# A change to a kernel

A Trainium2 kernel in raw Bass for eight cores. Each change is traced through the code before it is run; then its result is given, and at the end why.

## The inputs

From the reference program:

~~~python
kernel_name = 'mk_seq_preln_d1_jaxref_1024_af4056'
def setup_inputs(seed: int = 0):
    np.random.seed(seed)
    _w = jnp.asarray
    def _L0_attn_setup():
        import jax, jax.numpy as jnp
        import numpy as np
        import math
        HIDDEN = 1024
        HEADS = 16
        HEAD = HIDDEN // HEADS
        B, N = (2, 2048)
        NEG_INF = -10000.0
        key = jax.random.key(seed)
        k1, k2, k3, k4, k5 = jax.random.split(key, 5)
        s = 1.0 / math.sqrt(HIDDEN)
        return {'encodings': jax.random.normal(k1, (B, N, HIDDEN), dtype=jnp.float32), 'attn_w': jax.random.uniform(k2, (3 * HIDDEN, HIDDEN), minval=-s, maxval=s, dtype=jnp.float32), 'attn_b': jax.random.uniform(k3, (3 * HIDDEN,), minval=-s, maxval=s, dtype=jnp.float32), 'out_w': jax.random.uniform(k4, (HIDDEN, HIDDEN), minval=-s, maxval=s, dtype=jnp.float32), 'out_b': jax.random.uniform(k5, (HIDDEN,), minval=-s, maxval=s, dtype=jnp.float32)}
    _L0_attn_in = _L0_attn_setup()
    def _L0_ffn_setup():
        import jax, jax.numpy as jnp
        import numpy as np
        D_MODEL = 1024
        M = 64
        INNER = 16
        key = jax.random.key(seed)
        ks = jax.random.split(key, 9)
        def init(k, shape, fan_in):
            bound = 1.0 / np.sqrt(fan_in)
            return jax.random.uniform(k, shape, jnp.float32, -bound, bound)
        x = jax.random.normal(ks[0], (16, 4096, D_MODEL), dtype=jnp.float32)
        Win = init(ks[1], (D_MODEL, M), D_MODEL)
        bin_ = init(ks[2], (M,), D_MODEL)
        W1 = init(ks[3], (M, INNER), 1)
        b1 = init(ks[4], (M, INNER), 1)
        W2 = init(ks[5], (M, INNER), INNER)
        b2 = init(ks[6], (M,), INNER)
        Wout = init(ks[7], (M, D_MODEL), M)
        bout = init(ks[8], (D_MODEL,), M)
        return {'x': x, 'Win': Win, 'bin_': bin_, 'W1': W1, 'b1': b1, 'W2': W2, 'b2': b2, 'Wout': Wout, 'bout': bout}
    _L0_ffn_in = _L0_ffn_setup()
    _d = {
        "L0_attn_encodings": _L0_attn_in["encodings"],
        "L0_attn_attn_w": _L0_attn_in["attn_w"],
        "L0_attn_attn_b": _L0_attn_in["attn_b"],
        "L0_attn_out_w": _L0_attn_in["out_w"],
        "L0_attn_out_b": _L0_attn_in["out_b"],
        "L0_ffn_Win": _L0_ffn_in["Win"],
        "L0_ffn_bin_": _L0_ffn_in["bin_"],
        "L0_ffn_W1": _L0_ffn_in["W1"],
        "L0_ffn_b1": _L0_ffn_in["b1"],
        "L0_ffn_W2": _L0_ffn_in["W2"],
        "L0_ffn_b2": _L0_ffn_in["b2"],
        "L0_ffn_Wout": _L0_ffn_in["Wout"],
        "L0_ffn_bout": _L0_ffn_in["bout"],
    }
    _x0 = _d["L0_attn_encodings"]
    _d["L0_attn_encodings"] = jax.random.normal(jax.random.fold_in(jax.random.key(seed), 1), (32, 2048, 1024), dtype=_x0.dtype)
    del _x0
    return _d
~~~

## The kernel

This version passes the check below. Parts that the changes do not touch are left out, as marked.

~~~python
import numpy as np
import ml_dtypes
import concourse.bass as bass
import concourse.mybir as mybir
from concourse.bass_utils import run_bass_kernel_spmd
from contextlib import ExitStack
from collections import namedtuple
F32 = mybir.dt.float32
BF16 = mybir.dt.bfloat16
AF = mybir.ActivationFunctionType
ALU = mybir.AluOpType
NSEQ = 4
T = 2048
D = 1024
NH = 16
NP = 8
NG = 4
QB = 512
Step = namedtuple("Step", "kind i a b c0 c1")
PSF_KINDS = ("QK", "V", "OP", "SC", "FC", "WO", "BR")
def rounds_of(i):
    nkt = 4 * (i % NG + 1)
    return [(i, h, k0, k0 == 0, k0 + 4 == nkt) for h in range(NH) for k0 in range(0, nkt, 4)]
def slot_place(diag, j):
    if not diag:
        return (0, 0, 512), (512, 0, 512)
    return ((0, 0, 512), (512, 128, 384)) if j == 0 else ((256, 256, 256), (512, 384, 128))
def tokens(i, nst):
    epi, nx = i - 1, i + 1
    has_n, has_e = nx < nst, 0 <= epi < nst
    C, H = [], []
    def chain(kind, st, a=0, b=0, side=()):
        C.append((kind, st, a, b, 0, list(side)))
    def after(n, *side):
        C[min(n, len(C) - 1)][5].extend(side)
    if i == 0:
        for u in (1, 2, 3):
            for k in range(2):
                chain("QK", 0, u, k)
        for t in range(4):
            chain("V", 0, t, 1)
        for u in (4, 5, 6, 7):
            for k in range(2):
                chain("QK", 0, u, k)
        lead = len(C)
    elif i < nst:
        for t in range(4):
            chain("V", i, t, 1)
        for k in range(2):
            chain("QK", i, 7, k)
        lead = len(C)
    else:
        lead = 0
    op0 = len(C)
    if has_e:
        for t in range(4):
            for r in range(2):
                chain("OP", epi, t, r)
    if has_n:
        for u in range(3):
            for k in range(2):
                chain("QK", nx, u, k)
    if has_n:
        for t in range(2):
            chain("V", nx, t, 0)
    sc = len(C)
    if has_e:
        chain("SC", epi)
    if has_n:
        for t in range(2, 4):
            chain("V", nx, t, 0)
        for k in range(2):
            chain("QK", nx, 3, k)
    if has_e:
        chain("FC", epi)
        for t in range(4):
            for r in range(2):
                H.append(("WO", epi, t, r, len(C) + (t if has_n else 0), []))
    if has_n:
        for u in range(4, 7):
            for k in range(2):
                chain("QK", nx, u, k)
    if i == 0:
        for r in range(2):
            chain("BR", 0, r, 0)
    def first_half(st, at):
        after(at, ("LS", st, 0, 0), ("LS", st, 0, 1))
        after(at + 2, ("LR", st, 0, 0))
        after(at + 3, ("LN", st, 0, 0), ("LX", st, 2, 0))
        after(at + 4, ("LN", st, 0, 1), ("LX", st, 3, 0))
    if has_n:
# ... lines 92 to 98 left out
        for t in (2, 3):
            after(lead + 2 if has_e else lead - 1, ("LN", nx, 0, t), ("T1", nx, t, 0))
        if nx + 1 < nst:
            after(lead + 5, ("LX", nx + 1, 0, 0), ("LX", nx + 1, 1, 0))
            first_half(nx + 1, len(C) - 6)
    if has_e:
        for t in range(4):
            after((1, 2, lead, lead + 1)[t] if has_n else 0, ("LXR", epi, t, 0))
            for h in range(2):
                after(max(lead - 1, 0) + 2 * t + h if has_n else 0, ("XB", epi, t, h))
            after(op0 + 2 * t + 1, ("LS", epi, 1, t))
        after(op0 + 5, ("LR", epi, 1, 0))
        after(op0 + 6, ("LN", epi, 1, 0), ("T2", epi, 0, 0), ("LN", epi, 1, 1), ("T2", epi, 1, 0))
        after(min(op0 + 9, sc - 1), ("LR", epi, 1, 1))
        after(min(op0 + 10, sc - 1), ("LN", epi, 1, 2), ("T2", epi, 2, 0), ("LN", epi, 1, 3), ("T2", epi, 3, 0))
        for j in range(8):
            after(sc + (j // 2 if has_n else 0), ("RE", epi, j, 0))
    return C, H
PART = 2
MM_US = 0.216
SLOTS = (2, 2, 2, 2)
EVEN = (1, 1, 0.5, 0.5)
def round_us(r):
    even = EVEN[r[0] % NG]
    if r[4]:
        return 0.576, 10 * 0.029, 1.20 + even * 0.642
    return 0.688, 16 * 0.029, 1.842
def plan(nst):
    out = []
    def add(kind, i, a=0, b=0, c0=0, c1=8):
        out.append(Step(kind, i, a, b, c0, c1))
    def put(tok, c0=0, c1=8):
        kind, st, a, b, _, side = tok
        add(kind, st, a, b, c0, c1)
        if c1 == 8:
            for k in side:
                add(*k)
# ... lines 136 to 153 left out
    for i in range(nst + 1):
        C, H = tokens(i, nst)
# ... lines 156 to 161 left out
        def take_short():
            nonlocal nh, spent
            if nh < len(H) and H[nh][4] <= nc_:
                put(H[nh])
                nh += 1
                spent += MM_US
                return True
            return False
        def take_part():
            nonlocal nc_, at, spent
            if nc_ >= len(C):
                return False
            put(C[nc_], at, at + PART)
            spent += PART * MM_US
            at += PART
            if at == 8:
                nc_, at = nc_ + 1, 0
            return True
# ... lines 180 to 204 left out
class Waiter:
    def __init__(self, engine):
        self.engine = engine
        self.seen = {}
    def wait_ge(self, sem, value):
        if value > self.seen.get(sem.num, 0):
            self.engine.wait_ge(sem, value)
            self.seen[sem.num] = value
def build_program(nseq=NSEQ):
    nc = bass.Bass(target_bir_lowering=False, dynamic_dma_scratch_size=2048)
    def din(name, shape, dt=F32):
        return nc.dram_tensor(name, shape, dt, kind="ExternalInput").ap()
    x_h = din("x", [nseq, T, D])
    out_h = nc.dram_tensor("out", [nseq, T, D], F32, kind="ExternalOutput").ap()
    wqk_h = din("wqk_p", [NP, 128, 2048])
    wv_h = din("wv_r", [2, 128, 4096])
    ow_h = din("ow_r", [2, 128, 4096])
    bqk_h = din("bqk", [128, 16])
    bv_h = din("bv_t", [128, 8])
    ob_h = din("ob_row", [1, D])
    win_h = din("win2", [D, 128])
# ... lines 226 to 229 left out
    fmat_h = din("fmat", [D, 64])
    wout_h = din("wout_aug", [65, D])
    tril_h = din("tril", [128, 128], BF16)
    nst = nseq * NG
    steps = plan(nst)
    rounds = [r for i in range(nst) for r in rounds_of(i)]
    with ExitStack() as st:
        def sb(name, shape, dt):
            return st.enter_context(nc.sbuf_tensor(name, shape, dt))
        s_wqk = sb("s_wqk", [128, NP * 2048], BF16)
        s_wv = sb("s_wv", [128, 2 * 4096], BF16)
        s_ow = sb("s_ow", [128, 2 * 4096], BF16)
        s_win = sb("s_win", [128, 8 * 128], BF16)
        s_fmat = sb("s_fmat", [128, 8 * 64], BF16)
        s_wout = sb("s_wout", [65, 1024], BF16)
        s_k = sb("s_k", [128, NP * T], BF16)
        s_v = sb("s_v", [128, 16 * NH * 65], BF16)
        s_q = sb("s_q", [128, NP * QB], BF16)
        s_qx = sb("s_qx", [128, NP * QB], BF16)
        s_kst = [sb(f"s_kst{k}", [128, QB], BF16) for k in range(2)]
        s_xlnT = sb("s_xlnT", [128, 8 * QB], BF16)
        s_ct = [sb(f"s_ct{i}", [128, 8 * QB], BF16) for i in range(2)]
        s_probs = [sb(f"s_probs{i}", [128, 1024], BF16) for i in range(4)]
        s_xl = [sb(f"s_xl{i}", [128, 1024], F32) for i in range(2)]
        s_xr = [sb(f"s_xr{i}", [128, 1024], F32) for i in range(4)]
        s_xln = [[sb(f"s_xln{i}{k}", [128, 1024], BF16) for k in range(2)] for i in range(2)]
        s_combn = [sb(f"s_combn{k}", [128, 512], BF16) for k in range(2)]
        s_g = sb("s_g", [65, 512], BF16)
        s_s = s_xln[1][1][:, :].bitcast(F32)
        s_ob = sb("s_ob", [128, 1024], BF16)
        s_tril = sb("s_tril", [128, 128], BF16)
        s_bqk = sb("s_bqk", [128, 16], F32)
        s_w1 = sb("s_w1", [128, 8], F32)
        s_b1 = sb("s_b1", [128, 8], F32)
        s_bin = sb("s_bin", [128, 1], F32)
        s_b2 = sb("s_b2", [64, 1], F32)
        s_eps = sb("s_eps", [128, 1], F32)
        s_st = [sb(f"s_st{i}", [128, 48], F32) for i in range(2)]
        s_mv = [sb(f"s_mv{i}", [128, 8], F32) for i in range(2)]
        s_rs = [sb(f"s_rs{i}", [128, 4], F32) for i in range(2)]
        s_rc = [sb(f"s_rc{k}", [128, 4], F32) for k in range(2)]
        psS = st.enter_context(nc.psum_tensor("psS", [128, 3072], F32))
        psO = st.enter_context(nc.psum_tensor("psO", [128, 512], F32))
        psF0 = st.enter_context(nc.psum_tensor("psF", [128, 512], F32))
        psF = [psF0[:, :], psS[:, 2048:2560], psS[:, 2560:3072]]
        ones = s_xr[0][:, 512:1024].bitcast(BF16)
        bvb = s_xr[0][:, :].bitcast(BF16)
        obr = s_xr[1][:, :].bitcast(BF16)
        bank, nth, ended, used = {}, {}, [-3, -2, -1], [0, 0, 0]
        slot, after_exp, after_chain, chain_exp = {}, {}, {}, {}
        slot_used, slot_exp = [-3, -2, -1], [0, 0, 0]
        third, open_ = False, set()
        for pos, s in enumerate(steps):
            if s.kind == "S":
                third = SLOTS[s.i % NG] == 3
                for j in range(2):
                    ring = [k for k in range(3) if k < 2 or (third and not open_ & {1, 2})]
                    k = min(ring, key=lambda r: slot_used[r])
                    slot[s.a, j], after_exp[s.a, j] = k, slot_exp[k]
                    after_chain[s.a, j] = used[1:] if k == 2 else (0, 0)
                    slot_used[k], slot_exp[k] = 2 * pos + j, 2 * s.a + j + 1
            elif s.kind in PSF_KINDS:
                key = s[:4]
                if s.c0 == 0:
                    f = min([b for b in range(1 if third else 3) if b not in open_], key=lambda b: ended[b])
                    bank[key], nth[key] = f, used[f]
                    chain_exp[key] = slot_exp[2] if f else 0
                    used[f] += 1
                    open_.add(f)
                if s.c1 == 8:
                    ended[bank[key]] = pos
                    open_.discard(bank[key])
        masks_before, m_ = [], 0
        for r in rounds:
            masks_before.append(m_)
            m_ += 2 if r[4] else 0
        def on_act(s):
            return s.kind in ("QK", "V") and s.i % NG in (1, 2) and s.i > 0
        def sem(name):
            return st.enter_context(nc.semaphore(name))
        full = [sem(f"psF{f}_full") for f in range(3)]
        free = [sem(f"psF{f}_free") for f in range(3)]
        scored, expd, masked = sem("scored"), sem("expd"), sem("masked")
        attended, recipd, normed = sem("attended"), sem("recipd"), sem("normed")
        stat = [sem(f"stat{k}") for k in range(2)]
        mean = [sem(f"mean{k}") for k in range(2)]
        lnd = [sem(f"lnvar{k}") for k in range(2)]
        rstd = [sem(f"rstd{k}") for k in range(2)]
        xlnd = [sem(f"xln{k}") for k in range(2)]
        relud, biased = sem("relud"), sem("biased")
        xt_in = [sem(f"xlnT_from{k}") for k in range(2)]
        x2t_in = [sem(f"x2lnT_from{k}") for k in range(2)]
        ct_in = [sem(f"ct_from{k}") for k in range(2)]
        q_in = [sem(f"q_from{k}") for k in range(2)]
        k_in = [sem(f"k_from{k}") for k in range(2)]
        consts, init = sem("consts_in"), sem("init_done")
        ld_xl = [sem(f"xl{t}_in") for t in range(2)]
        ld_xr = [sem(f"xr{t}_in") for t in range(4)]
        stored = [sem(f"out{t}_stored") for t in range(4)]
        ld_wqk = [sem(f"wqk{u}_in") for u in range(NP)]
        ld_wv = [sem(f"wv{r}_in") for r in range(2)]
        ld_ow = [sem(f"ow{r}_in") for r in range(2)]
        ld_ffn, ld_row = sem("ffn_in"), sem("bias_rows_in")
        blk = st.enter_context(nc.Block())
        def tok0(i):
            return divmod(i, NG)[0], divmod(i, NG)[1] * QB
        def token_cols(buf, t):
            return buf[:, :].rearrange("p (c t) -> p c t", c=8)[:, :, t * 128:(t + 1) * 128]
        def psum_ready(w, key):
            w.wait_ge(full[bank[key]], nth[key] + 1)
        def out_of_psum(w, key):
            w.wait_ge(free[bank[key]], nth[key] + 1)
        def x_source(i, t):
            return (s_xr[t], ld_xr[t], 16) if i == 0 and t >= 2 else (
                s_xl[t % 2], ld_xl[t % 2], 16 * (1 if i == 0 else 2 * i + t // 2))
        def sync(e):
            w = Waiter(e)
            for s in steps:
# ... lines 348 to 356 left out
                elif s.kind == "LXR":
# ... lines 358 to 365 left out
                    sq, o = tok0(i)
                    e.dma_start(s_xr[t][:, :], x_h[sq, o + t * 128:o + (t + 1) * 128, :]).then_inc(ld_xr[t], 16)
                elif s.kind == "T1":
                    w.wait_ge(xlnd[0], 4 * i + t + 1)
                    if i:
                        for q in range(4):
                            psum_ready(w, ("V", i - 1, q, 1))
                        for k in range(2):
                            psum_ready(w, ("QK", i - 1, 7, k))
                    e.dma_start_transpose(token_cols(s_xlnT, t), s_xln[0][t % 2][:, :]).then_inc(xt_in[t % 2], 16)
                elif s.kind == "T2":
                    w.wait_ge(xlnd[1], 4 * i + t + 1)
                    for r in range(2):
                        psum_ready(w, ("OP", i, t, r))
                    e.dma_start_transpose(token_cols(s_ct[i % 2], t),
                                          s_xln[1][t % 2][:, :]).then_inc(x2t_in[t % 2], 16)
                elif s.kind == "CT":
                    unit = i * NP + t
# ... lines 384 to 389 left out
                elif s.kind == "QK" and s.c1 == 8:
                    u = s.a
                    out_of_psum(w, s[:4])
                    if s.b:
                        src = s_kst[u % 2][:, :].rearrange("p (m e t) -> p m e t", m=2, e=2)
                        o = u * T + (i % NG) * QB
                        dst = s_k[:, o:o + QB].rearrange("p (m h t) -> p m h t", m=2, h=2)
                        for hd in range(2):
                            for par in range(2):
                                e.dma_start(dst[64 * par:64 * par + 64, :, hd, :],
                                            src[64 * hd:64 * hd + 64, :, par, :]).then_inc(k_in[u % 2], 16)
                    else:
                        c = slice(u * QB, (u + 1) * QB)
                        e.dma_start(s_qx[0:64, c], s_q[64:128, c]).then_inc(q_in[u % 2], 16)
                        e.dma_start(s_qx[64:128, c], s_q[0:64, c]).then_inc(q_in[u % 2], 16)
                elif s.kind == "WO" and s.b == 1:
                    out_of_psum(w, ("WO", i, t, 0))
                    out_of_psum(w, ("WO", i, t, 1))
                    sq, o = tok0(i)
                    e.dma_start(out_h[sq, o + t * 128:o + (t + 1) * 128, :], s_xr[t][:, :]).then_inc(stored[t], 16)
            for t in range(4):
                w.wait_ge(stored[t], 16 * nst)
        def tensor(e):
            w = Waiter(e)
            def chain(s, f, lhs, rhs, rows=128):
                for c in range(s.c0, s.c1):
                    mm = e.matmul(psF[f][0:rows, :], lhs(c), rhs(c), start=c == 0, stop=c == 7,
                                  skip_group_check=True)
                    if c == 7:
                        mm.then_inc(full[f], 1)
            for s in steps:
                i, a, b = s.i, s.a, s.b
                if s.kind in PSF_KINDS:
                    key = s[:4]
                    f = bank[key]
                    if s.c0 == 0:
                        if nth[key]:
                            w.wait_ge(free[f], nth[key])
                        if chain_exp[key]:
                            w.wait_ge(expd, chain_exp[key])
                if s.kind == "S":
                    _, h, k0, _, diag = rounds[a]
                    u, hd = divmod(h, 2)
                    w.wait_ge(q_in[u % 2], 32 * (4 * i + u // 2 + 1))
                    w.wait_ge(k_in[u % 2], 64 * (4 * i + u // 2 + 1))
                    for j in range(2):
                        if after_exp[a, j]:
                            w.wait_ge(expd, after_exp[a, j])
                        for k in range(2):
                            if after_chain[a, j][k]:
                                w.wait_ge(free[k + 1], after_chain[a, j][k])
                        ko = u * T + (k0 + 2 * j + hd) * 128
                        for half in range(2):
                            col, q0, nq = slot_place(diag, j)[half]
# ... lines 444 to 446 left out
                            mm = e.matmul(psS[:, o:o + nq], s_k[lo:lo + 64, ko:ko + 128],
                                          q[lo:lo + 64, u * QB + q0:u * QB + q0 + nq],
                                          start=True, stop=True, skip_group_check=True)
                        mm.then_inc(scored, 1)
                elif s.kind == "A":
                    _, h, k0, first, last = rounds[a]
                    head = i * NH + h
                    if first:
                        w.wait_ge(init, 1)
                        if head:
                            w.wait_ge(normed, head)
                        for t in range(4):
                            out_of_psum(w, ("V", i, t, h // 8))
                    for j in range(2):
# ... lines 461 to 464 left out
                        P = s_probs[(a % 2) * 2 + j]
                        for half in range(2):
                            kt = k0 + 2 * j + half
                            col, q0, _ = slot_place(last, j)[half]
                            for t in range(q0 // 128, 4):
                                o = col + t * 128 - q0
                                mm = e.matmul(psO[:, t * 65:(t + 1) * 65], P[:, o:o + 128],
                                              s_v[:, (kt * NH + h) * 65:(kt * NH + h + 1) * 65],
                                              start=first and j == 0 and half == 0 and t == 0,
                                              stop=last and j == 1 and half == 1, skip_group_check=True)
                    mm.then_inc(attended, 1)
                elif s.kind == "QK":
                    if i == 0 and s.c0 == 0:
                        w.wait_ge(ld_wqk[a], 16)
                    for k in range(2):
                        w.wait_ge(xt_in[k], 32 * (i + 1))
                    o = a * 2048 + b * 128
                    chain(s, f, lambda c: s_wqk[:, o + c * 256:o + c * 256 + 128],
                          lambda c: s_xlnT[:, c * QB:(c + 1) * QB])
                elif s.kind == "V":
                    if i == 0 and s.c0 == 0:
                        w.wait_ge(ld_wv[b], 16)
                    w.wait_ge(xt_in[a % 2], 32 * i + 16 * (a // 2 + 1))
                    chain(s, f, lambda c: s_xlnT[:, c * QB + a * 128:c * QB + (a + 1) * 128],
                          lambda c: s_wv[:, b * 4096 + c * 512:b * 4096 + (c + 1) * 512])
                elif s.kind == "OP":
                    for k in range(2):
                        w.wait_ge(ct_in[k], 64 * (i + 1))
                    ct = s_ct[i % 2]
                    chain(s, f, lambda c: ct[:, c * QB + a * 128:c * QB + (a + 1) * 128],
                          lambda c: s_ow[:, b * 4096 + c * 512:b * 4096 + (c + 1) * 512])
                elif s.kind == "SC":
                    for k in range(2):
                        w.wait_ge(x2t_in[k], 32 * (i + 1))
                    w.wait_ge(ld_ffn, 48)
                    ct = s_ct[i % 2]
                    chain(s, f, lambda c: s_win[:, c * 128:(c + 1) * 128],
                          lambda c: ct[:, c * QB:(c + 1) * QB])
                elif s.kind == "FC":
                    w.wait_ge(relud, 8 * (i + 1))
                    ct = s_ct[i % 2]
                    chain(s, f, lambda c: s_fmat[:, c * 64:(c + 1) * 64],
                          lambda c: ct[:, c * QB:(c + 1) * QB], rows=64)
                elif s.kind == "WO":
                    out_of_psum(w, ("FC", i, 0, 0))
                    e.matmul(psF[f], s_g[0:65, a * 128:(a + 1) * 128], s_wout[0:65, b * 512:(b + 1) * 512],
                             start=True, stop=True, skip_group_check=True).then_inc(full[f], 1)
                elif s.kind == "BR":
                    w.wait_ge(ld_ow[a], 16)
                    w.wait_ge(ld_row, 32)
                    w.wait_ge(init, 1)
                    for c in range(s.c0, s.c1):
                        e.matmul(psF[f], bvb[:, c:c + 1].broadcast_to([128, 128]),
                                 s_ow[:, a * 4096 + c * 512:a * 4096 + (c + 1) * 512],
                                 start=c == 0, stop=False, skip_group_check=True)
                    if s.c1 == 8:
                        e.matmul(psF[f], ones[0:1, 0:128], obr[0:1, a * 512:(a + 1) * 512],
                                 start=False, stop=True, skip_group_check=True).then_inc(full[f], 1)
        def evacuate(e, w, s):
            i, a, b = s.i, s.a, s.b
            key = s[:4]
            f = bank[key]
            act = on_act(s)
            if s.kind == "QK":
                dst = s_kst[a % 2][:, :] if b else s_q[:, a * QB:(a + 1) * QB]
                if b and 4 * i + a // 2:
                    w.wait_ge(k_in[a % 2], 64 * (4 * i + a // 2))
                bias = s_bqk[:, a + 8 * b:a + 8 * b + 1]
                w.wait_ge(consts, 16 * 6)
                psum_ready(w, key)
                if act:
                    e.activation(dst, psF[f], AF.Identity, bias=bias).then_inc(free[f], 1)
                else:
                    e.tensor_scalar(dst, psF[f], bias, None, ALU.add).then_inc(free[f], 1)
                return
            tt = (i % NG) * 4 + a
            dst = s_v[:, (tt * NH + 8 * b) * 65:(tt * NH + 8 * b + 8) * 65].rearrange(
                "p (h l) -> p h l", l=65)[:, :, 0:64]
            src = psF[f].rearrange("p (h l) -> p h l", l=64)
            psum_ready(w, key)
            if act:
                e.copy(dst, src).then_inc(free[f], 1)
            else:
                e.tensor_copy(dst, src).then_inc(free[f], 1)
        def vector(e):
            w = Waiter(e)
            e.memset(s_eps[:, :], 1e-5)
            e.memset(s_g[64:65, :], 1.0)
            e.memset(ones[0:1, 0:128], 1.0)
            e.memset(s_v[:, :].rearrange("p (t l) -> p t l", l=65)[:, :, 64:65], 1.0).then_inc(init, 1)
            nstat = [0, 0]
            for s in steps:
# ... lines 557 to 573 left out
                elif s.kind == "LS":
# ... lines 575 to 579 left out
                    for h in range(2):
                        if a:
                            out_of_psum(w, ("OP", i, b, h))
                        e.bn_stats(s_st[a][:, b * 12 + h * 6:b * 12 + h * 6 + 6],
                                   src[:, h * 512:(h + 1) * 512]).then_inc(stat[a], 1)
                        nstat[a] += 1
                    w.wait_ge(stat[a], nstat[a])
                    e.bn_aggr(s_mv[a][:, b * 2:b * 2 + 2], s_st[a][:, b * 12:b * 12 + 12]).then_inc(mean[a], 1)
                elif s.kind == "LN":
# ... lines 589 to 591 left out
                    if a and i:
                        w.wait_ge(relud, 8 * i)
                    if i or b >= 2:
                        w.wait_ge(done, 32 * i + 16 * (b // 2))
# ... lines 596 to 603 left out
                elif s.kind in ("QK", "V"):
                    if not on_act(s):
                        evacuate(e, w, s)
                elif s.kind == "OP" or s.kind == "WO":
                    xr = s_xr[a][:, b * 512:(b + 1) * 512]
                    w.wait_ge(biased, 8 * i + 2 * a + b + 1)
                    psum_ready(w, key)
                    e.tensor_tensor(xr, psF[bank[key]], xr, ALU.add).then_inc(free[bank[key]], 1)
                elif s.kind == "SC":
                    if i:
                        w.wait_ge(relud, 8 * i)
                    w.wait_ge(consts, 16 * 6)
                    psum_ready(w, key)
                    e.tensor_scalar(s_s, psF[bank[key]], s_bin[:, 0:1], None,
                                    ALU.add).then_inc(free[bank[key]], 1)
                elif s.kind == "FC":
                    if i:
                        psum_ready(w, ("WO", i - 1, 3, 1))
                        psum_ready(w, ("WO", i - 1, 3, 0))
                    psum_ready(w, key)
                    e.tensor_scalar(s_g[0:64, :], psF[bank[key]][0:64, :], s_b2[:, 0:1], None,
                                    ALU.add).then_inc(free[bank[key]], 1)
                elif s.kind == "BR":
                    psum_ready(w, key)
                    e.tensor_copy(s_ob[:, a * 512:(a + 1) * 512],
                                  psF[bank[key]]).then_inc(free[bank[key]], 1)
        def scalar(e):
            w = Waiter(e)
            for dst, src in ((s_tril, tril_h), (s_bqk, bqk_h), (s_w1, w1_h), (s_b1, b1_h), (s_bin, bin_h),
                             (s_b2, b2_h)):
                e.dma_start(dst[:, :], src).then_inc(consts, 16)
            for s in steps:
                i, a, b = s.i, s.a, s.b
                if s.kind == "S":
                    diag = rounds[a][4]
                    for j in range(2):
                        c0, c1 = (0, 1024) if not diag else (0, 896) if j == 0 else (256, 640)
                        if a >= 2:
                            w.wait_ge(attended, a - 1)
                        w.wait_ge(scored, 2 * a + j + 1)
                        o = slot[a, j] * 1024
                        e.activation(s_probs[(a % 2) * 2 + j][:, c0:c1], psS[:, o + c0:o + c1], AF.Exp, bias=0.0,
                                     scale=0.125).then_inc(expd, 1)
                elif s.kind == "LR":
                    w.wait_ge(init, 1)
                    w.wait_ge(mean[a], 4 * i + 2 * b + 2)
                    var = s_mv[a][:, b * 4:b * 4 + 4].rearrange("p (j k) -> p j k", k=2)[:, :, 1:2]
                    rs = s_rs[a][:, 2 * b:2 * b + 2]
                    e.activation(rs.unsqueeze(2), var, AF.Ln, bias=s_eps[:, 0:1]).then_inc(lnd[a], 1)
                    w.wait_ge(lnd[a], 2 * i + b + 1)
                    e.activation(rs, rs, AF.Exp, scale=-0.5).then_inc(rstd[a], 1)
                elif s.kind == "RE":
                    out_of_psum(w, ("SC", i, 0, 0))
                    w.wait_ge(consts, 16 * 6)
                    e.activation(s_ct[i % 2][:, a * QB:(a + 1) * QB], s_s, AF.Relu,
                                 bias=s_b1[:, a:a + 1], scale=s_w1[:, a:a + 1]).then_inc(relud, 1)
                elif s.kind in ("QK", "V") and s.c1 == 8 and on_act(s):
                    evacuate(e, w, s)
        def gpsimd(e):
            w = Waiter(e)
            def wqk(u):
                e.dma_start(s_wqk[:, u * 2048:(u + 1) * 2048], wqk_h[u]).then_inc(ld_wqk[u], 16)
            def wv(r):
                e.dma_start(s_wv[:, r * 4096:(r + 1) * 4096], wv_h[r]).then_inc(ld_wv[r], 16)
            wqk(0)
            wv(0)
            for k in range(2):
                w.wait_ge(xt_in[k], 32)
            for u in range(1, 4):
                wqk(u)
            wv(1)
            for u in range(4, 8):
                wqk(u)
            for r in range(2):
                e.dma_start(s_ow[:, r * 4096:(r + 1) * 4096], ow_h[r]).then_inc(ld_ow[r], 16)
            e.dma_start(s_win[:, :].rearrange("p (c f) -> p c f", c=8),
                        win_h.rearrange("(c p) f -> p c f", c=8)).then_inc(ld_ffn, 16)
            e.dma_start(s_fmat[:, :].rearrange("p (c f) -> p c f", c=8),
                        fmat_h.rearrange("(c p) f -> p c f", c=8)).then_inc(ld_ffn, 16)
            e.dma_start(s_wout[:, :], wout_h).then_inc(ld_ffn, 16)
            e.dma_start(bvb[:, 0:8], bv_h).then_inc(ld_row, 16)
            e.dma_start(obr[0:1, 0:1024], ob_h).then_inc(ld_row, 16)
            w.wait_ge(consts, 16 * 6)
            for s in steps:
                i, a, b = s.i, s.a, s.b
                if s.kind == "S":
                    if not rounds[a][4]:
                        continue
                    for j in range(2):
                        c0, step = (0, 512) if j == 0 else (256, 256)
                        dg = s_probs[(a % 2) * 2 + j][:, c0:c0 + 2 * step].rearrange(
                            "p (h c) -> p h c", h=2)[:, :, 0:128]
                        tri = s_tril[:, :].unsqueeze(1).broadcast_to([128, 2, 128])
                        w.wait_ge(expd, 2 * a + j + 1)
                        e.tensor_tensor(dg, dg, tri, ALU.mult).then_inc(masked, 1)
                elif s.kind == "XB":
                    for r in range(2):
                        out_of_psum(w, ("BR", 0, r, 0))
                    w.wait_ge(ld_xr[a], 16 * (i + 1 + (a >= 2)))
                    c = slice(b * 512, (b + 1) * 512)
                    e.tensor_tensor(s_xr[a][:, c], s_xr[a][:, c], s_ob[:, c], ALU.add).then_inc(biased, 1)
        blk.sync(sync)
# ... lines 706 to 731 left out
    def by_half(w):
        return np.ascontiguousarray(
            w.reshape(8, 128, 2, 512).transpose(2, 1, 0, 3).reshape(2, 128, 4096))
    bqk = np.ascontiguousarray(
        np.concatenate([ab[q_rows].reshape(8, 128), ab[k_rows].reshape(8, 128)], axis=0).T)
    def halves(w):
        return np.ascontiguousarray(
            np.concatenate([w[:, 0::2], w[:, 1::2]], axis=0).astype(np.float32))
# ... lines 740 to 742 left out
        for par in range(2):
# ... lines 744 to 758 left out
def kernel(**inputs):
    x = np.asarray(inputs["L0_attn_encodings"])
    shared = prep_inputs(inputs)
    nc = build_program(NSEQ)
    in_maps = []
    for core in range(8):
        m = dict(shared)
        m["x"] = np.ascontiguousarray(x[core * NSEQ:(core + 1) * NSEQ])
        in_maps.append(m)
    res = run_bass_kernel_spmd(nc, in_maps, core_ids=list(range(8)))
    return np.concatenate([r["out"] for r in res.results], axis=0)
~~~

## The check

Each version is built for the chip and then run in the instruction-level simulator with its race detector on. The run must end, and the outputs must be finite and agree with the reference within bounds. A version can fail by a data race, a semaphore race, a deadlock, NaN or inf, wrong values, a read of memory that it has not written, or a refusal by the build. The simulator fills memory that was never written with NaN and refuses most reads of bytes that still belong to an earlier tile.

## Change 1, to the kernel above

~~~diff
--- before.py
+++ after.py
@@ -34,12 +34,12 @@
     def after(n, *side):
         C[min(n, len(C) - 1)][5].extend(side)
     if i == 0:
-        for u in (1, 2, 3):
+        for u in (1, 2, 3, 4):
             for k in range(2):
                 chain("QK", 0, u, k)
         for t in range(4):
             chain("V", 0, t, 1)
-        for u in (4, 5, 6, 7):
+        for u in (5, 6, 7):
             for k in range(2):
                 chain("QK", 0, u, k)
         lead = len(C)
@@ -56,22 +56,32 @@
         for t in range(4):
             for r in range(2):
                 chain("OP", epi, t, r)
+    if i == 0:
+        for t in range(4):
+            chain("V", nx, t, 0)
     if has_n:
         for u in range(3):
             for k in range(2):
                 chain("QK", nx, u, k)
-    if has_n:
+    if has_n and has_e:
         for t in range(2):
             chain("V", nx, t, 0)
     sc = len(C)
-    if has_e:
+    if i == nst:
+        for g in range(2):
+            chain("SC", epi, g)
+            chain("FC", epi, g)
+            for t in (2 * g, 2 * g + 1):
+                for r in range(2):
+                    H.append(("WO", epi, t, r, len(C), []))
+    elif has_e:
         chain("SC", epi)
     if has_n:
-        for t in range(2, 4):
+        for t in range(2 if has_e else 4, 4):
             chain("V", nx, t, 0)
         for k in range(2):
             chain("QK", nx, 3, k)
-    if has_e:
+    if has_e and i < nst:
         chain("FC", epi)
         for t in range(4):
             for r in range(2):
@@ -107,6 +117,15 @@
             for h in range(2):
                 after(max(lead - 1, 0) + 2 * t + h if has_n else 0, ("XB", epi, t, h))
             after(op0 + 2 * t + 1, ("LS", epi, 1, t))
+    if i == nst:
+        for t in (1, 3):
+            after(op0 + 2 * t + 1, ("LR", epi, 1, t // 2))
+            for q in (t - 1, t):
+                after(op0 + 2 * t + 1, ("LN", epi, 1, q), ("T2", epi, q, 0))
+        for g in range(2):
+            for j in range(8):
+                after(sc + 2 * g, ("RE", epi, j, g))
+    elif has_e:
         after(op0 + 5, ("LR", epi, 1, 0))
         after(op0 + 6, ("LN", epi, 1, 0), ("T2", epi, 0, 0), ("LN", epi, 1, 1), ("T2", epi, 1, 0))
         after(min(op0 + 9, sc - 1), ("LR", epi, 1, 1))
@@ -116,7 +135,7 @@
     return C, H
 PART = 2
 MM_US = 0.216
-SLOTS = (2, 2, 2, 2)
+SLOTS = (2, 2, 2, 3)
 EVEN = (1, 1, 0.5, 0.5)
 def round_us(r):
     even = EVEN[r[0] % NG]
@@ -264,6 +283,7 @@
         s_bin = sb("s_bin", [128, 1], F32)
         s_b2 = sb("s_b2", [64, 1], F32)
         s_eps = sb("s_eps", [128, 1], F32)
+        s_warm = sb("s_warm", [128, 1], F32)
         s_st = [sb(f"s_st{i}", [128, 48], F32) for i in range(2)]
         s_mv = [sb(f"s_mv{i}", [128, 8], F32) for i in range(2)]
         s_rs = [sb(f"s_rs{i}", [128, 4], F32) for i in range(2)]
@@ -290,6 +310,8 @@
                     slot_used[k], slot_exp[k] = 2 * pos + j, 2 * s.a + j + 1
             elif s.kind in PSF_KINDS:
                 key = s[:4]
+                if s.kind in ("OP", "SC", "FC", "WO") and s.i == nst - 1:
+                    third = False
                 if s.c0 == 0:
                     f = min([b for b in range(1 if third else 3) if b not in open_], key=lambda b: ended[b])
                     bank[key], nth[key] = f, used[f]
@@ -320,8 +342,8 @@
         xt_in = [sem(f"xlnT_from{k}") for k in range(2)]
         x2t_in = [sem(f"x2lnT_from{k}") for k in range(2)]
         ct_in = [sem(f"ct_from{k}") for k in range(2)]
-        q_in = [sem(f"q_from{k}") for k in range(2)]
-        k_in = [sem(f"k_from{k}") for k in range(2)]
+        q_in = [sem(f"q{u}_in") for u in range(NP)]
+        k_in = [sem(f"k{u}_in") for u in range(NP)]
         consts, init = sem("consts_in"), sem("init_done")
         ld_xl = [sem(f"xl{t}_in") for t in range(2)]
         ld_xr = [sem(f"xr{t}_in") for t in range(4)]
@@ -331,6 +353,13 @@
         ld_ow = [sem(f"ow{r}_in") for r in range(2)]
         ld_ffn, ld_row = sem("ffn_in"), sem("bias_rows_in")
         blk = st.enter_context(nc.Block())
+        def passes(i):
+            return 2 if i == nst - 1 else 1
+        def pass_tokens(i, g):
+            n = QB // passes(i)
+            return slice(g * n, (g + 1) * n)
+        def relus(i, g):
+            return 8 * (i + g + 1)
         def tok0(i):
             return divmod(i, NG)[0], divmod(i, NG)[1] * QB
         def token_cols(buf, t):
@@ -397,11 +426,11 @@
                         for hd in range(2):
                             for par in range(2):
                                 e.dma_start(dst[64 * par:64 * par + 64, :, hd, :],
-                                            src[64 * hd:64 * hd + 64, :, par, :]).then_inc(k_in[u % 2], 16)
+                                            src[64 * hd:64 * hd + 64, :, par, :]).then_inc(k_in[u], 16)
                     else:
                         c = slice(u * QB, (u + 1) * QB)
-                        e.dma_start(s_qx[0:64, c], s_q[64:128, c]).then_inc(q_in[u % 2], 16)
-                        e.dma_start(s_qx[64:128, c], s_q[0:64, c]).then_inc(q_in[u % 2], 16)
+                        e.dma_start(s_qx[0:64, c], s_q[64:128, c]).then_inc(q_in[u], 16)
+                        e.dma_start(s_qx[64:128, c], s_q[0:64, c]).then_inc(q_in[u], 16)
                 elif s.kind == "WO" and s.b == 1:
                     out_of_psum(w, ("WO", i, t, 0))
                     out_of_psum(w, ("WO", i, t, 1))
@@ -413,7 +442,8 @@
             w = Waiter(e)
             def chain(s, f, lhs, rhs, rows=128):
                 for c in range(s.c0, s.c1):
-                    mm = e.matmul(psF[f][0:rows, :], lhs(c), rhs(c), start=c == 0, stop=c == 7,
+                    mv = rhs(c)
+                    mm = e.matmul(psF[f][0:rows, 0:mv.shape[-1]], lhs(c), mv, start=c == 0, stop=c == 7,
                                   skip_group_check=True)
                     if c == 7:
                         mm.then_inc(full[f], 1)
@@ -430,8 +460,8 @@
                 if s.kind == "S":
                     _, h, k0, _, diag = rounds[a]
                     u, hd = divmod(h, 2)
-                    w.wait_ge(q_in[u % 2], 32 * (4 * i + u // 2 + 1))
-                    w.wait_ge(k_in[u % 2], 64 * (4 * i + u // 2 + 1))
+                    w.wait_ge(q_in[u], 32 * (i + 1))
+                    w.wait_ge(k_in[u], 64 * (i + 1))
                     for j in range(2):
                         if after_exp[a, j]:
                             w.wait_ge(expd, after_exp[a, j])
@@ -483,7 +513,7 @@
                           lambda c: s_xlnT[:, c * QB:(c + 1) * QB])
                 elif s.kind == "V":
                     if i == 0 and s.c0 == 0:
-                        w.wait_ge(ld_wv[b], 16)
+                        w.wait_ge(ld_wv[b], 32)
                     w.wait_ge(xt_in[a % 2], 32 * i + 16 * (a // 2 + 1))
                     chain(s, f, lambda c: s_xlnT[:, c * QB + a * 128:c * QB + (a + 1) * 128],
                           lambda c: s_wv[:, b * 4096 + c * 512:b * 4096 + (c + 1) * 512])
@@ -495,22 +525,20 @@
                           lambda c: s_ow[:, b * 4096 + c * 512:b * 4096 + (c + 1) * 512])
                 elif s.kind == "SC":
                     for k in range(2):
-                        w.wait_ge(x2t_in[k], 32 * (i + 1))
+                        w.wait_ge(x2t_in[k], 32 * i + (32 if passes(i) == 1 else 16 * (a + 1)))
                     w.wait_ge(ld_ffn, 48)
-                    ct = s_ct[i % 2]
-                    chain(s, f, lambda c: s_win[:, c * 128:(c + 1) * 128],
-                          lambda c: ct[:, c * QB:(c + 1) * QB])
+                    ct = s_ct[i % 2][:, :].rearrange("p (c t) -> p c t", c=8)[:, :, pass_tokens(i, a)]
+                    chain(s, f, lambda c: s_win[:, c * 128:(c + 1) * 128], lambda c: ct[:, c, :])
                 elif s.kind == "FC":
-                    w.wait_ge(relud, 8 * (i + 1))
-                    ct = s_ct[i % 2]
-                    chain(s, f, lambda c: s_fmat[:, c * 64:(c + 1) * 64],
-                          lambda c: ct[:, c * QB:(c + 1) * QB], rows=64)
+                    w.wait_ge(relud, relus(i, a))
+                    ct = s_ct[i % 2][:, :].rearrange("p (c t) -> p c t", c=8)[:, :, pass_tokens(i, a)]
+                    chain(s, f, lambda c: s_fmat[:, c * 64:(c + 1) * 64], lambda c: ct[:, c, :], rows=64)
                 elif s.kind == "WO":
-                    out_of_psum(w, ("FC", i, 0, 0))
+                    out_of_psum(w, ("FC", i, a * passes(i) // 4, 0))
                     e.matmul(psF[f], s_g[0:65, a * 128:(a + 1) * 128], s_wout[0:65, b * 512:(b + 1) * 512],
                              start=True, stop=True, skip_group_check=True).then_inc(full[f], 1)
                 elif s.kind == "BR":
-                    w.wait_ge(ld_ow[a], 16)
+                    w.wait_ge(ld_ow[a], 32)
                     w.wait_ge(ld_row, 32)
                     w.wait_ge(init, 1)
                     for c in range(s.c0, s.c1):
@@ -527,8 +555,8 @@
             act = on_act(s)
             if s.kind == "QK":
                 dst = s_kst[a % 2][:, :] if b else s_q[:, a * QB:(a + 1) * QB]
-                if b and 4 * i + a // 2:
-                    w.wait_ge(k_in[a % 2], 64 * (4 * i + a // 2))
+                if b and (i or a >= 2):
+                    w.wait_ge(k_in[(a - 2) % NP], 64 * (i if a < 2 else i + 1))
                 bias = s_bqk[:, a + 8 * b:a + 8 * b + 1]
                 w.wait_ge(consts, 16 * 6)
                 psum_ready(w, key)
@@ -614,14 +642,16 @@
                         w.wait_ge(relud, 8 * i)
                     w.wait_ge(consts, 16 * 6)
                     psum_ready(w, key)
-                    e.tensor_scalar(s_s, psF[bank[key]], s_bin[:, 0:1], None,
+                    tk = pass_tokens(i, a)
+                    e.tensor_scalar(s_s[:, tk], psF[bank[key]][:, 0:tk.stop - tk.start], s_bin[:, 0:1], None,
                                     ALU.add).then_inc(free[bank[key]], 1)
                 elif s.kind == "FC":
-                    if i:
+                    if i and a == 0:
                         psum_ready(w, ("WO", i - 1, 3, 1))
                         psum_ready(w, ("WO", i - 1, 3, 0))
                     psum_ready(w, key)
-                    e.tensor_scalar(s_g[0:64, :], psF[bank[key]][0:64, :], s_b2[:, 0:1], None,
+                    tk = pass_tokens(i, a)
+                    e.tensor_scalar(s_g[0:64, tk], psF[bank[key]][0:64, 0:tk.stop - tk.start], s_b2[:, 0:1], None,
                                     ALU.add).then_inc(free[bank[key]], 1)
                 elif s.kind == "BR":
                     psum_ready(w, key)
@@ -632,6 +662,8 @@
             for dst, src in ((s_tril, tril_h), (s_bqk, bqk_h), (s_w1, w1_h), (s_b1, b1_h), (s_bin, bin_h),
                              (s_b2, b2_h)):
                 e.dma_start(dst[:, :], src).then_inc(consts, 16)
+            w.wait_ge(init, 1)
+            e.activation(s_warm[:, :], s_eps[:, 0:1], AF.Exp)
             for s in steps:
                 i, a, b = s.i, s.a, s.b
                 if s.kind == "S":
@@ -653,9 +685,10 @@
                     w.wait_ge(lnd[a], 2 * i + b + 1)
                     e.activation(rs, rs, AF.Exp, scale=-0.5).then_inc(rstd[a], 1)
                 elif s.kind == "RE":
-                    out_of_psum(w, ("SC", i, 0, 0))
+                    out_of_psum(w, ("SC", i, b, 0))
                     w.wait_ge(consts, 16 * 6)
-                    e.activation(s_ct[i % 2][:, a * QB:(a + 1) * QB], s_s, AF.Relu,
+                    tk = pass_tokens(i, b)
+                    e.activation(s_ct[i % 2][:, a * QB + tk.start:a * QB + tk.stop], s_s[:, tk], AF.Relu,
                                  bias=s_b1[:, a:a + 1], scale=s_w1[:, a:a + 1]).then_inc(relud, 1)
                 elif s.kind in ("QK", "V") and s.c1 == 8 and on_act(s):
                     evacuate(e, w, s)
@@ -663,26 +696,40 @@
             w = Waiter(e)
             def wqk(u):
                 e.dma_start(s_wqk[:, u * 2048:(u + 1) * 2048], wqk_h[u]).then_inc(ld_wqk[u], 16)
-            def wv(r):
-                e.dma_start(s_wv[:, r * 4096:(r + 1) * 4096], wv_h[r]).then_inc(ld_wv[r], 16)
+            def wv_part(r, k):
+                c = slice(r * 4096 + k * 2048, r * 4096 + (k + 1) * 2048)
+                e.dma_start(s_wv[:, c], wv_h[r][:, k * 2048:(k + 1) * 2048]).then_inc(ld_wv[r], 16)
+            def ow_part(r, k):
+                c = slice(r * 4096 + k * 2048, r * 4096 + (k + 1) * 2048)
+                e.dma_start(s_ow[:, c], ow_h[r][:, k * 2048:(k + 1) * 2048]).then_inc(ld_ow[r], 16)
+            def late_weights(h):
+                if h < 2:
+                    wqk(3 + h)
+                elif h < 4:
+                    wv_part(1, h - 2)
+                elif h < 7:
+                    wqk(h + 1)
+                elif h < 11:
+                    ow_part((h - 7) // 2, (h - 7) % 2)
+                elif h == 11:
+                    e.dma_start(bvb[:, 0:8], bv_h).then_inc(ld_row, 16)
+                    e.dma_start(obr[0:1, 0:1024], ob_h).then_inc(ld_row, 16)
+                    e.dma_start(s_win[:, :].rearrange("p (c f) -> p c f", c=8),
+                                win_h.rearrange("(c p) f -> p c f", c=8)).then_inc(ld_ffn, 16)
+                elif h == 12:
+                    e.dma_start(s_fmat[:, :].rearrange("p (c f) -> p c f", c=8),
+                                fmat_h.rearrange("(c p) f -> p c f", c=8)).then_inc(ld_ffn, 16)
+                    e.dma_start(s_wout[:, :], wout_h).then_inc(ld_ffn, 16)
+            w.wait_ge(ld_xr[2], 16)
             wqk(0)
-            wv(0)
             for k in range(2):
                 w.wait_ge(xt_in[k], 32)
-            for u in range(1, 4):
-                wqk(u)
-            wv(1)
-            for u in range(4, 8):
-                wqk(u)
-            for r in range(2):
-                e.dma_start(s_ow[:, r * 4096:(r + 1) * 4096], ow_h[r]).then_inc(ld_ow[r], 16)
-            e.dma_start(s_win[:, :].rearrange("p (c f) -> p c f", c=8),
-                        win_h.rearrange("(c p) f -> p c f", c=8)).then_inc(ld_ffn, 16)
-            e.dma_start(s_fmat[:, :].rearrange("p (c f) -> p c f", c=8),
-                        fmat_h.rearrange("(c p) f -> p c f", c=8)).then_inc(ld_ffn, 16)
-            e.dma_start(s_wout[:, :], wout_h).then_inc(ld_ffn, 16)
-            e.dma_start(bvb[:, 0:8], bv_h).then_inc(ld_row, 16)
-            e.dma_start(obr[0:1, 0:1024], ob_h).then_inc(ld_row, 16)
+            wv_part(0, 0)
+            wv_part(0, 1)
+            w.wait_ge(k_in[0], 64)
+            w.wait_ge(q_in[0], 32)
+            wqk(1)
+            wqk(2)
             w.wait_ge(consts, 16 * 6)
             for s in steps:
                 i, a, b = s.i, s.a, s.b
@@ -696,6 +743,8 @@
                         tri = s_tril[:, :].unsqueeze(1).broadcast_to([128, 2, 128])
                         w.wait_ge(expd, 2 * a + j + 1)
                         e.tensor_tensor(dg, dg, tri, ALU.mult).then_inc(masked, 1)
+                    if i == 0:
+                        late_weights(rounds[a][1])
                 elif s.kind == "XB":
                     for r in range(2):
                         out_of_psum(w, ("BR", 0, r, 0))
~~~

### Trace

1. Hunks in order.
   - `tokens`, i = 0: `QK` u = 4 moves ahead of `V(0,t,1)`, and all four `V(nx,t,0)` move ahead of `QK nx 0..2`.
   - `tokens`, i = nst: `SC`/`FC` split into two passes g, with `WO` after each pass. `LR`/`LN`/`T2` move to chains op0+3 and op0+7, and `RE` is emitted per pass.
   - `SLOTS[3]` becomes 3, so psS columns 2048:3072 (banks of psF[1], psF[2]) serve as a score slot. `third` is cleared for the last tile's epilogue.
   - `s_warm` is added, 4 bytes per partition.
   - `q_in`/`k_in` become one semaphore per u, with new wait values.
   - `chain` takes its width from the moving operand.
   - `ld_wv`, `ld_ow` wait 32, because each load is split in two.
   - `SC`, `FC`, `RE` and their evacuations use `pass_tokens`. `SC` waits `32 * i + 16 * (a + 1)` in the last tile.
   - gpsimd: weight loads are spread over the diagonal rounds of i = 0.

2. Lines of plan, tokens, sync, vector and tensor are partly left out. The exact interleaving of `S` with the chains therefore cannot be read.

3. Per-u semaphores. One K unit issues 4 DMAs of 16, so `k_in[u]` gains 64 per tile, and `S` waits `64 * (i + 1)`. Q issues 2, gaining 32, and the wait is `32 * (i + 1)`. Reuse of s_kst[a % 2]: for a = 5 the earlier user is u = 3 of the same tile, wait 64·(i+1). For a = 1, i = 2 it is u = 7 of tile 1, wait 64·2 = 128. For a = 0, i = 1 it is u = 6, wait 64. `(a - 2) % NP` gives 3, 7, 6. The counts agree with the increments.

4. Split weights. `wv_part(0,0)` and `wv_part(0,1)` give `ld_wv[0]` 32 in total. The only wait is for 32, the full total, so no partial sum can satisfy it. `ld_ow[r]` is the same: h = 7, 8 load r = 0 and h = 9, 10 load r = 1. `ld_ffn` still receives 3 × 16 = 48 and `ld_row` 32. Units: 0, 1, 2 up front, 3 and 4 at h = 0, 1, then 5, 6, 7 at h = 4, 5, 6. All eight arrive under the same names.

5. Can the late loads deadlock? `late_weights(h)` follows gpsimd's wait for `expd` of round h, and so follows S(h) on TensorE. For i = 0 there are 16 rounds and 38 chains: QK 1–4 (8), V (4), QK 5–7 (6), V nx (4), QK nx 0–3 (8), QK nx 4–6 (6), BR (2), about 2.4 per round. QK 3 starts at chain 4, near round 2, and needs round 0. QK 7 starts at chain 16, near round 6 or 7, and needs round 6. Scores of later rounds may be issued ahead. A cycle needs QK 7 placed before S(6) in the step list, which the left-out plan lines decide. The printed lines do not show one.

6. `V(1,t,0)` moved early. It writes s_v tiles tt = 4..7, which no round of tile 0 reads (kt 0..3). It needs `xt_in[t % 2]` at 32 + 16·(t//2 + 1). `T1(1,2)` and `T1(1,3)` hang on chain lead − 1, whose waits are on `V(0,q,1)` and `QK(0,7,k)`, both earlier on TensorE. So TensorE stalls, but no circular wait follows.

7. Third score slot. `S` into k = 2 waits `free[1]`, `free[2]` at `used[1:]`, and a later chain in banks 1 or 2 waits `expd` at `chain_exp`. Both directions are ordered. With `third` true, a new chain may take only f = 0. If a `WO` were placed while a partial chain holds bank 0, `min` would get an empty list. Whether `take_short` runs mid-chain is in left-out lines, so this stays open.

8. Warm activation. `w.wait_ge(init, 1)` is met by the memset after that of s_eps on VectorE. ScalarE's wait is on an increment of a later VectorE memset, which also covers the earlier memset of s_eps. s_warm has no reader. Closed.

9. Last tile, ordering of the passes. Take nst = 16, epi = 15. C is OP 0..7, then SC(0), FC(0), SC(1), FC(1) at 8..11. Chain 3's side: LS 1, LR 0, LN 0, T2 0, LN 1, T2 1. Chain 7's side: LS 3, LR 1, LN 2, T2 2, LN 3, T2 3. `relus(15,0)` = 128 and `relus(15,1)` = 136, matching 8 RE per pass after 120. `WO` waits for `FC` pass `a * 2 // 4` = 0, 0, 1, 1. SC(0) reads ct tokens 0..255, and T2 2, 3 write tokens 256..511, so s_ct itself is disjoint.

10. Does any other buffer lose protection? `s_s = s_xln[1][1][:, :].bitcast(F32)` puts s_s on the bytes of s_xln[1][1]. Token tiles 1 and 3 both use that buffer: `T2` reads `s_xln[1][t % 2]`. Before the change, SC waited `32 * (i + 1)` on both `x2t_in`, so all four transposes had finished before the evacuation wrote s_s.

11. Now SC(0) waits only 32·15 + 16 = 496 on each semaphore. T2 0 brings `x2t_in[0]` to 496 and T2 1 brings `x2t_in[1]` to 496. T2 3 brings `x2t_in[1]` to 512, which nothing before SC(0)'s evacuation waits for. VectorE runs LN 3, which writes s_xln[1][1] after waiting `32 * i + 16`, then the SC branch: `relud` 8·15 = 120, `consts`, `psum_ready`. It then writes `s_s[:, 0:256]`, the first 1024 of the buffer's 2048 bytes per partition.

12. Might another wait order T2 3's read before that write? `relud` 120 belongs to tile 14. `psum_ready` covers SC(0)'s matmuls, whose waits are `x2t_in` at 496, `ld_ffn`, and bank frees belonging to OP chains. T2 3 itself waits `xlnd[1]` at 64 and the OP psum. None implies its completion. The DMA reads all 1024 bf16 columns of s_xln[1][1] while VectorE overwrites half of them. Issue on sync does not mean the read is finished; the Trainium skill's DMA page makes the completion semaphore the only ordering available. The vector SC branch is printed whole, so no unseen wait closes it.

13. Remaining last-tile accesses. SC(1) waits 512 on both, and writes s_s[256:512]. RE of pass 0 reads s_s[0:256], which SC(1) does not touch. FC evacuations write disjoint columns of s_g. These are ordered.

14. Ranking. The unordered T2 3 read against the SC(0) write of s_s exists on every schedule. The placement risks of steps 5 and 7 rest on unseen lines and would be met earlier only if present. The expected failure is a data race on s_xln[1][1] / s_s in the final tile's epilogue.

Verdict before the run: it fails with a data race (chance of passing: 6 in 100).

### Result

The version failed with a data race.

~~~text
RaceCondition: Single-core race (core 0)
WRITE(s_xln11) without proper synchronization with prior op WRITE(s_xln11) which is DVE instruction #1627, but this WRITE is only synchronized with DVE instructions through #1624.
Prior Instruction I-28604 : DVE TensorScalarPtr out=[dt.bfloat16@s_xln11_set:[[1024, 128], [1, 512]]] in=[dt.float32@s_xr3_set:[[1024, 128], [1, 512]], dt.float32@s_mv1_set+6:[[8, 128], [1, 1]], dt.float32@s_rs1_set+3:[[4, 128], [1, 1]]] op0=AluOpType.subtract reverse0=False op1=AluOpType.mult reverse1=False apply_transpose=False is_tensor_scalar_addr=False is_scalar_tensor_tensor=False is_tensor_tensor_scan=False negate_second_output=False 
Current Instruction I-28607 : DVE TensorScalarPtr out=[dt.float32@s_xln11_set:[[512, 128], [1, 256]]] in=[dt.float32@psF_set:[[512, 128], [1, 256]], dt.float32@s_bin_set:[[1, 128], [1, 1]]] op0=AluOpType.add reverse0=False op1=AluOpType.bypass reverse1=False apply_transpose=False is_tensor_scalar_addr=False is_scalar_tensor_tensor=False is_tensor_tensor_scan=False negate_second_output=False  update:S[psF0_free]++1
~~~

## Trying a fix

Steps 10 to 12 found this overlap. Current I-28607 is `SC` pass 0 writing `s_s`; prior I-28604, DVE #1627, is `LN` 3 (`s_xr3`) writing the same buffer. The message names that write, not the `T2` 3 read. One `x2t_in[1]` wait before the evacuation orders both.

~~~diff
--- before.py
+++ after.py
@@ -644,4 +644,5 @@
                     psum_ready(w, key)
                     tk = pass_tokens(i, a)
+                    w.wait_ge(x2t_in[1], 32 * (i + 1))
                     e.tensor_scalar(s_s[:, tk], psF[bank[key]][:, 0:tk.stop - tk.start], s_bin[:, 0:1], None,
                                     ALU.add).then_inc(free[bank[key]], 1)
~~~

For i = 15 the wait is 512, reached only when T2 3 completes, and T2 3 waited for LN 3 through xlnd[1]. Both accesses therefore precede the write to s_s. T2 3 needs LN 3 and the OP chains, all earlier in the step list, so no cycle appears. TensorE keeps its split waits. Earlier tiles already implied this count. The remaining risk is a second fault in the last epilogue that this race hid. Chance of passing: 88 in 100.

The patched version passed the check.

The run confirms that the added wait orders both accesses to the shared bytes; no chip ran it. The patch cures the fault. `SC` pass 0's matmuls can still start before T2 3 ends, but its evacuation, and the `RE`, `FC` and `WO` after it, now follow T2 3, so that overlap is given up. The same count in TensorE's `SC` wait for `x2t_in[1]` would also do, but would hold pass 0's matmuls too.

## Why change 1 failed

The rule, as the detector applies it, is that program order on VectorE does not order two writes of the same bytes. Before the change TensorE's full wait before `SC` protected both accesses, and the evacuation inherited it.

A chip could be harmed: T2 3's DMA read is equally unordered. Whether the two DVE writes alone would go wrong there is not settled.

The trace in hindsight. The verdict before the run was right, and steps 10 to 12 decided it. The trace named T2 3's read against SC(0)'s write; the message names LN 3's write. Both lose the same wait, and step 11 set LN 3 and SC(0) side by side without asking what orders them.

Step 8 is false at "the memset after that of s_eps": that memset is `s_g`, while `init` is raised by the `s_v` memset, third after `s_eps`. Its closing still holds. Step 5 is too narrow at "A cycle needs QK 7 placed before S(6)": any chain placed before the round that loads its weights would do it, and V(0,0,1), at chain 8, needs `wv_part(1, 1)` of round 3.

Steps 2, 5 and 7 rested on left-out lines. The patched version keeps those lines, so its pass settles the doubts of steps 5 and 7 for the simulator.

To carry over. When a wait is lowered so that a pass starts after part of its input, list every buffer that the old full wait also guarded, aliased scratch included, and check both the pending DMA reads and the same-engine writes of those bytes.
